# A change to a kernel

A Trainium2 kernel in raw Bass for eight cores. Each change is traced through the code before it is run; then its result is given, and at the end why.

## The inputs

From the reference program:

~~~python
kernel_name = 'mk_dlrm_tower_d1_rec_r8_030a97'
~~~

The reference program's inputs, by name, type and shape, before any split over the cores:

~~~text
dense_ctx: float32 [2048, 16]
ids: int32 [2048, 40]
tbl_0: float32 [12500, 32]
tbl_1: float32 [1250, 32]
tbl_2: float32 [12500, 32]
tbl_3: float32 [125000, 32]
tbl_4: float32 [1000, 32]
tbl_5: float32 [1250, 32]
tbl_6: float32 [12500, 32]
tbl_7: float32 [1250, 32]
tbl_8: float32 [125000, 32]
tbl_9: float32 [1000, 32]
tbl_10: float32 [1000, 32]
tbl_11: float32 [12500, 32]
tbl_12: float32 [1250, 32]
tbl_13: float32 [12500, 32]
tbl_14: float32 [1000, 32]
tbl_15: float32 [1250, 32]
tbl_16: float32 [1000, 32]
tbl_17: float32 [125000, 32]
tbl_18: float32 [12500, 32]
tbl_19: float32 [12500, 32]
tbl_20: float32 [12500, 32]
tbl_21: float32 [1250, 32]
tbl_22: float32 [12500, 32]
tbl_23: float32 [1000, 32]
tbl_24: float32 [1250, 32]
tbl_25: float32 [1250, 32]
tbl_26: float32 [1250, 32]
tbl_27: float32 [1000, 32]
tbl_28: float32 [12500, 32]
tbl_29: float32 [12500, 32]
tbl_30: float32 [12500, 32]
tbl_31: float32 [12500, 32]
tbl_32: float32 [1000, 32]
tbl_33: float32 [1000, 32]
tbl_34: float32 [12500, 32]
tbl_35: float32 [1000, 32]
tbl_36: float32 [12500, 32]
tbl_37: float32 [1250, 32]
tbl_38: float32 [1000, 32]
tbl_39: float32 [1000, 32]
W_top1: float32 [796, 512]
b_top1: float32 [512]
W_top2: float32 [512, 256]
b_top2: float32 [256]
W_top3: float32 [256, 1]
L0_rec_bilinear_matrices: float32 [780, 32, 32]
~~~

## The kernel

This version passes the check below. Parts that the changes do not touch are left out, as marked.

~~~python
from contextlib import ExitStack
import numpy as np
import concourse.bass as bass
from concourse import mybir
F32 = mybir.dt.float32
F32R = mybir.dt.float32r
I32 = mybir.dt.int32
ALU = mybir.AluOpType
ACT = mybir.ActivationFunctionType
AX = mybir.AxisListType
CORES = 8
NF = 40
E = 32
BATCH = 2048
B = BATCH // CORES
P = 128
TILES = B // P
NPAIR = NF * (NF - 1) // 2
DENSE = 16
H1, H2 = 512, 256
DIN = NPAIR + DENSE
BANK = 512
RUN = BANK // E
FAST = 256
M1, M2 = H1 // P, H2 // P
QUADS = P // E
DRING = 3
SRING = 3
TRING = 3
GMAX = 4
STACKS = 4
GROUPS = [(f, 4) for f in range(NF - 4, 0, -4)] + [(2, 2), (0, 2)]
NG = len(GROUPS)
CHUNKS = (16 * E,) * 5 + (64 * E, 51 * E)
NSEL = 5
UNIT = 2 * CHUNKS[0]
UNITS = NSEL * QUADS * CHUNKS[0] // UNIT
CUTS = 4
PIECES = [(c, n * x // cuts, n * (x + 1) // cuts)
          for c, n in enumerate(CHUNKS) for cuts in [1 if c < NSEL else CUTS] for x in range(cuts)]
NP = len(PIECES)
MLP = [("zt", 0)] + [("h1", m) for m in range(M1)] + [("h2", 0), ("y", 0)]
NMLP = len(MLP)
class Region:
    def __init__(self, b, j0=0, nj=0):
        self.b, self.j0, self.nj = b, j0, nj
        self.tail = b is None
        self.ii = [NF - 1] if self.tail else [2 * b, 2 * b + 1]
        self.n = NF // 2 if self.tail else 2 * nj
        self.kind = None
        self.z = self.w = None
        self.block = None
        self.off = None
    def runs(self):
        if self.tail:
            runs = [(NF - 1, a, min(RUN, self.n - a)) for a in range(0, self.n, RUN)]
        else:
            runs = [(i, x * self.nj, self.nj) for x, i in enumerate(self.ii)]
        return [(i, a * E, max(nj * E, FAST)) for i, a, nj in runs]
    def pairs(self):
        if self.tail:
            return [(NF - 1, j) for j in range(0, NF, 2)]
        return [(i, self.j0 + x + k) for x, i in enumerate(self.ii) for k in range(self.nj)]
class Plan:
    D_RUNS = (12, 15, 29, 31, 32)
    TAIL_AT = -11
    LATE_D = 2
    LOAD_AFTER = (-1, 0, -1, -1, 0, 1, -1, 0)
    TWO_SLOTS = 7
    POOL_BLK = (2, 3, 4)
    POOL_LEFT = (16, 16, 16)
    DVE_BLK = (0,)
    ACT_D = ((2,), (1, 2))
    ACT_PAIRS = 3
    URGENT = {"hi_w": -27.5, "lo_w": -11, "unit": 15, "save": 18, "hi": -7, "lo": 0, "tr": -34.5, "stack": -24,
              "mult": 28, "reduce": -36.5, "step": 0.5, "sum": 2, "bsum": -21, "mlp": 18.5, "mlp_save": -1,
              "pre": 13.5, "asum": -2}
    URGENT_LAST = {"hi_w": 32.5, "lo_w": -1, "unit": -5.5, "save": -22, "hi": -23.5, "lo": 2, "tr": -15,
                   "stack": -27.5, "mult": 8.5, "reduce": -4, "step": 2, "sum": 1, "bsum": -21, "mlp": 1,
                   "mlp_save": 6.5, "pre": -11.5, "asum": 3}
    NUDGE = {"step 62": -18, "sum 8 3": 15, "mlp 5 0": 12, "reduce 38": 12, "stack 1 6": 6, "hi 1 9": -6,
             "step 65": 6, "step 59": -3, "sum 7 14": -12, "sum 1 15": 6, "mult 53": -12, "lo_w 7": 6, "sum 3 16": -3}
    LOOK = 220
    ACT_FIXED, DVE_FIXED, SIGNAL, PASS = 60, 69, 350, 100
    GATHER_AT, GATHER = 7250, 1040
    LOAD_AT, LOAD = 4700, 730
    COPY_AT, COPY, COPY_AHEAD = 4510, 740, -11
    ACT_SUM = 214
    WARM = 34000
    def __init__(self):
# ... lines 91 to 122 left out
        self.ns = ns = len(steps)
        self.end = TILES * ns
        self.nblk = len(self.blk_n)
        self.blk_z = [sum(self.blk_n[:k]) for k in range(self.nblk)]
        self.blk_first = [min(s for s, r in enumerate(steps) if r.block == k) for k in range(self.nblk)]
        self.blk_last = [max(s for s, r in enumerate(steps) if r.block == k) for k in range(self.nblk)]
        self.blk_steps = [[s for s, r in enumerate(steps) if r.block == k] for k in range(self.nblk)]
        self.d_steps = [s for s, r in enumerate(steps) if r.kind == "D"]
        self.d_index = {s: k for k, s in enumerate(self.d_steps)}
        self.nd = len(self.d_steps)
        assert all(d < self.nd - self.LATE_D for d in self.ACT_D[-1])
        self.act_no = {g: x + 1 for x, g in enumerate(
            t * ns + self.d_steps[d] for t in range(TILES) for d in sorted(self.ACT_D[t]))}
        self.red_no = {g: x + 1 for x, g in enumerate(
            g for g in range(self.end) if (steps[g % ns].kind == "D" and g not in self.act_no) or
            (g >= (TILES - 1) * ns and steps[g % ns].block in self.DVE_BLK))}
        z = self.zd = sum(self.blk_n)
        late = self.d_steps[self.nd - self.LATE_D:]
# ... lines 141 to 161 left out
        for r in steps:
            for k, pr in enumerate(r.pairs()):
                self.rows[r.z + k] = pr
        self.w_pairs = [pr for r in steps for pr in r.pairs()]
        assert sorted((min(p), max(p)) for p in self.w_pairs) == [(i, j) for i in range(NF) for j in range(i + 1, NF)]
        self.pieces = [(u * UNIT, (u + 1) * UNIT, ("unit", u)) for u in range(UNITS)]
        self.chunk_at, a = [], 0
        for c, n in enumerate(CHUNKS):
            self.chunk_at.append(a)
            if c >= NSEL:
# ... lines 172 to 182 left out
        assert seen == len(self.pieces)
        of = {i: q for q, (f, n) in enumerate(GROUPS) for i in range(f, f + n)}
        self.x_need = [max(of[i] for i in r.ii) for r in steps]
        self.x_first = [min(s for s, r in enumerate(steps) if not r.tail and any(of[i] == q for i in r.ii))
                        for q in range(NG)]
        self.x_last = [max(s for s, r in enumerate(steps) if any(of[i] == q for i in r.ii)) for q in range(NG)]
        self.load_first = {}
        for q in range(NG):
            uses = [s for s, r in enumerate(steps) if any(of[j] == q for _, j in r.pairs())]
            self.load_first.setdefault(min(uses), []).append(q)
        self.rows_left = [E] * (TILES * self.nblk)
        for b, left in zip(self.POOL_BLK, self.POOL_LEFT):
            self.rows_left[self.nblk + b] = left
        for b in self.DVE_BLK:
            self.rows_left[(TILES - 1) * self.nblk + b] = 1
        counts = {"zt": self.kz, "h1": self.kc, "h2": M1 * M2, "y": M2}
        self.mlp_count = [counts[what] for what, _ in MLP]
        self.plan_orders()
    def plan_orders(self):
        steps, ns, nblk, end = self.steps, self.ns, self.nblk, self.end
        U = self.URGENT
        def gathered(t, q):
            f, n = GROUPS[q]
            return self.GATHER_AT + self.GATHER * (t * NF + NF - f)
        loaded = [self.LOAD_AT + self.LOAD * x for x in range(NSEL)]
        at = loaded[-1]
        for x in range(NSEL, NP):
            q = self.LOAD_AFTER[x - NSEL]
            at = max(at, gathered(0, q) if q >= 0 else 0) + self.LOAD
            loaded.append(at)
        done = {}
        copied = {}
        def when(what):
            kind = what[0]
            if kind == "gathered":
                return gathered(*what[1:])
            if kind == "loaded":
                return loaded[what[1]]
# ... lines 221 to 230 left out
            if kind == "added":
                if what not in done:
# ... lines 233 to 237 left out
                    if None in x:
                        return None
                    done[what] = max(x + [gathered(TILES - 1, NG - 1) - 1500]) + 150 + 2.1 * E // 2 * steps[g % ns].n
                return done[what]
            return done.get(what)
        self.pool_steps = [(TILES - 1) * ns + s for b in self.POOL_BLK for s in self.blk_steps[b]]
        def act(n):
            return n / 1.2 + self.ACT_FIXED
        def dve(n):
            return n / 0.96 + self.DVE_FIXED
        need = [(min(s for s, w in enumerate(self.w_need) if ("unit", u) in w)) for u in range(UNITS)]
        need_w = [need[PIECES[x][0] * (UNITS // NSEL)] if x < NSEL else
                  min(s for s, w in enumerate(self.w_need) if ("copy", PIECES[x][0], 0) in w) - self.COPY_AHEAD
                  for x in range(NP)]
        kinds = {}
        def add(kind, what, engines, waits, urgency, t=0):
            lead = (self.URGENT_LAST if t else U)[kind] + self.NUDGE.get(" ".join(map(str, what)), 0)
            kinds.setdefault(kind, []).append((what, engines, waits, urgency + lead))
        for x, (c, lo, hi) in enumerate(PIECES):
            add("hi_w", ("hi_w", x), {"act": act(hi - lo) + 40}, [("loaded", x)], need_w[x])
            add("lo_w", ("lo_w", x), {"dve": dve(hi - lo)}, [("hi_w", x)], need_w[x])
        for u in range(UNITS):
            add("unit", ("unit", u), {"pe": 4 * 216}, [("lo_w", u // (UNITS // NSEL))], need[u])
            add("save", ("save", u), {"act": act(UNIT), "dve": dve(UNIT)}, [("unit", u)], need[u])
        for t in range(TILES):
            for q, (f, n) in enumerate(GROUPS):
                g, k = t * ns + self.x_first[q], t * NG + q
                old = [("tr",) + divmod(k - SRING, NG)] if k >= SRING else []
                add("hi", ("hi", t, q), {"act": act(n * E) + 40}, [("gathered", t, q)] + old, g, t)
                add("lo", ("lo", t, q), {"dve": dve(n * E)}, [("hi", t, q)], g, t)
                free = [("unit", UNITS - 1)] if f < 2 * QUADS and not t else []
# ... lines 269 to 272 left out
        def summed(g):
            if g not in self.act_no:
                return ("reduce", g)
            n = steps[g % ns].n
            return ("asum", g, (n - 1) // self.ACT_PAIRS * self.ACT_PAIRS)
        for g in range(end):
# ... lines 279 to 285 left out
            if r.kind == "D":
# ... lines 287 to 289 left out
                else:
                    waits += [("lo_w", x) for x in range(NSEL)]
            elif s == self.blk_first[r.block]:
                k = t * nblk + r.block
                if k == 1:
                    waits.append(("copied", NSEL, QUADS - 1))
                elif k > 1:
                    waits.append(("sum", k - 2, self.rows_left[k - 2] - 1))
            add("mult", ("mult", g), {"dve": dve(r.n * E)}, waits, g, t)
# ... lines 299 to 301 left out
            if g in self.red_no:
                add("reduce", ("reduce", g), {"dve": dve(r.n * E)}, [("mult", g)], g, t)
        for k in range(TILES * nblk - 1):
            t, b = divmod(k, nblk)
            rows = self.rows_left[k]
            by = (k + 2) // nblk * ns + self.blk_first[(k + 2) % nblk] if k + 2 < TILES * nblk else end
            for e in range(rows):
                last = t * ns + self.blk_last[b]
# ... lines 310 to 313 left out
            add("bsum", ("bsum", k), {"act": act(P)}, [("sum", k, rows - 1)], by, t)
        for x, (what, m) in enumerate(MLP):
            g = ns + U["mlp"] * (x + 1) / len(MLP)
            for c in range(self.mlp_count[x]):
# ... lines 318 to 327 left out
        for c in range(nblk - 1):
            add("pre", ("pre", c), {"pe": 2 * M1 * self.PASS}, [("bsum", (TILES - 1) * nblk + c)], end + c)
        free = {"act": 4700, "dve": 1000, "pe": 5000}
        self.order = {e: [] for e in free}
        self.slot, self.before = {}, {}
# ... lines 333 to 337 left out
        def slot_of(what):
            best = None
            for x in slots:
                t = 0 if used[x] is None else when(("save" if used[x][0] == "unit" else "mult", used[x][1]))
                if t is not None and (best is None or t < best[0]):
                    best = (t, x)
            return best
        while any(head[k] < len(v) for k, v in kinds.items()):
            found = {}
            for kind, work in kinds.items():
# ... lines 348 to 356 left out
                else:
                    if kind in ("unit", "step"):
# ... lines 359 to 361 left out
                        ready = max(ready, best[0])
                    if kind == "tr" or (kind == "mlp" and what[2] == 0):
                        if side_stage is not None:
                            continue
# ... lines 366 to 388 left out
            head[kind] += 1
            if kind in ("unit", "step"):
                if what == ("step", end - self.TWO_SLOTS):
                    mine = slot_of(what)[1]
                    self.free_slot = min((x for x in slots if x != mine), key=lambda x: used[x][1])
                    self.free_after = used[self.free_slot][1]
                    slots.remove(self.free_slot)
                x = slot_of(what)[1]
                self.slot[what], self.before[what] = x, used[x]
                used[x] = what
            if kind == "tr":
                side = ("stack",) + what[1:]
            if kind == "mlp":
                x, c = what[1:]
                side, side_stage = ("mlp_save", x), (None if c == self.mlp_count[x] - 1 else x)
def build_tower(nc, args, out, plan):
    steps, ns, nd, nblk = plan.steps, plan.ns, plan.nd, plan.nblk
    kc, kz = plan.kc, plan.kz
    ndmax = max(r.n for r in steps if r.kind == "D")
    tables = [args[f"tbl_{f}"] for f in range(NF)]
    ids, dense = args["ids"], args["dense_ctx"]
    out_rows = out.rearrange("(t b) o -> t (o b)", b=P)
    last = TILES - 1
    with ExitStack() as ctx:
        def sb(name, shape, dt=F32):
            return ctx.enter_context(nc.sbuf_tensor(name, shape, dt))
        def psum(name, shape, dt=F32):
            return ctx.enter_context(nc.psum_tensor(name, shape, dt))
        def sem(name):
            return ctx.enter_context(nc.semaphore(name))
        w_stack = sb("w_stack", [P, NPAIR * E], F32R)
        x_stack = sb("x_stack", [P, (NF + GMAX) * P], F32R)
        prod_blk = [sb(f"prod_blk{k}", [P, E * P]) for k in range(2)]
        prod_d = sb("prod_d", [P, DRING, ndmax * E])
        emb = [sb(f"emb{t}", [P, NF * E]) for t in range(TILES)]
        split = sb("split", [P, SRING, GMAX, 2, E])
        idx = [sb(f"idx{t}", [P, NF], I32) for t in range(TILES)]
        z = [sb(f"z{t}", [P, plan.nz]) for t in range(TILES)]
        zt = [sb(f"zt{t}", [P, kc, P]) for t in range(TILES)]
        h1t = sb("h1t", [P, M1, P])
        h2t = sb("h2t", [P, M2, P])
        y_row = [sb(f"y_row{t}", [1, P]) for t in range(TILES)]
        w1 = sb("w1", [P, kc, H1])
        w2 = sb("w2", [P, M1, H2])
        w3 = sb("w3", [P, M2])
        b1 = sb("b1", [P, M1])
        b2 = sb("b2", [P, M2])
        ident = sb("ident", [P, P])
        t_ps = psum("t_ps", [P, TRING, 2 * BANK])
        side_ps = psum("side_ps", [P, BANK])
        sum_ps = psum("sum_ps", [P, BANK])[:, 0:P]
        sel_zero = sem("sel_zero")
        sel_ready = sem("sel_ready")
        piece_in = [sem(f"piece_in{x}") for x in range(NP)]
        piece_hi = [sem(f"piece_hi{x}") for x in range(NP)]
        piece_split = [sem(f"piece_split{x}") for x in range(NP)]
        unit_made = sem("unit_made")
        unit_saved = [sem(f"unit_saved{u}") for u in range(UNITS)]
        copied = {c: [sem(f"copied{c}_{q}") for q in range(QUADS)] for c in range(NSEL, len(CHUNKS))}
        ident_in = sem("ident_in")
        w1_in = sem("w1_in")
        consts_in = sem("consts_in")
        idx_in = [sem(f"idx_in{t}") for t in range(TILES)]
        dense_in = sem("dense_in")
        gathered = [[sem(f"gathered{t}_{q}") for q in range(NG)] for t in range(TILES)]
        hi_done = sem("hi_done")
        lo_done = sem("lo_done")
        stack_tr = sem("stack_tr")
        stack_ready = sem("stack_ready")
        t_ready = sem("t_ready")
        prod_done = sem("prod_done")
        dsum_done = sem("dsum_done")
        bsum_done = sem("bsum_done")
        bsum_saved = sem("bsum_saved")
        mlp_done = sem("mlp_done")
        mlp_saved = sem("mlp_saved")
        z_end_tr = sem("z_end_tr")
        z_end_saved = sem("z_end_saved")
        h1_end_done = sem("h1_end_done")
        h1_end_act = sem("h1_end_act")
        h1_end_dve = sem("h1_end_dve")
        h2_end_done = sem("h2_end_done")
        h2_end_act = sem("h2_end_act")
        h2_end_dve = sem("h2_end_dve")
        act_summed = sem("act_summed")
        pool_added = sem("pool_added")
        pool_summed = sem("pool_summed")
        y_end_done = sem("y_end_done")
        y_end_saved = sem("y_end_saved")
        y_stored = sem("y_stored")
        raw, hi_part, lo_part = [], [], []
        spare = [prod_d[:].rearrange("p k n -> p (k n)"), emb[last][:, :]]
        n = CHUNKS[0]
        room = [(a, k) for a in spare for k in range(a.shape[1] // n)]
        tail = plan.chunk_at[-1]
        assert len(room) >= NSEL and tail + 2 * NSEL * n <= NPAIR * E
        for c in range(NSEL):
            a, k = room[c]
            raw.append(a[:, k * n:(k + 1) * n])
            hi_part.append(w_stack[:, tail + 2 * c * n:tail + (2 * c + 1) * n])
            lo_part.append(w_stack[:, tail + (2 * c + 1) * n:tail + (2 * c + 2) * n])
        for c, a in ((NSEL, prod_blk[1][:, :]), (NSEL + 1, w1[:].rearrange("p k n -> p (k n)"))):
            n = CHUNKS[c]
            raw.append(a[:, 0:n])
            lo_part.append(a[:, 0:n].bitcast(F32R))
            hi_part.append(a[:, n:2 * n].bitcast(F32R))
        sel = x_stack[:, 0:2 * QUADS * P].rearrange("p (q h m) -> p q h m", h=2, m=P)
        def rows_of(t, q):
            f, n = GROUPS[q]
            return emb[t][:, f * E:(f + n) * E].rearrange("p (f e) -> p f e", e=E)
        def split_of(t, q):
            return split[:, (t * NG + q) % SRING, 0:GROUPS[q][1], :, :]
        def pairs_of(r, t, slot):
            if r.tail:
                xj = emb[t][:, :].rearrange("p (b two e) -> p b two e", two=2, e=E)[:, :, 0, :]
                return t_ps[:, slot, 0:r.n * E].rearrange("p (n e) -> p n e", e=E), xj
            w = emb[t][:, r.j0 * E:(r.j0 + r.nj) * E]
            xj = bass.AP(w.tensor, w.offset, [list(w.ap[0]), [E, 2], [E, r.nj], [1, E]])
            tv = t_ps[:, slot, :].rearrange("p (two n e) -> p two n e", two=2, e=E)
            return tv[:, :, 0:r.nj, :], xj
        def blk_view(k):
            return prod_blk[k % 2][:, :].rearrange("p (e n) -> p e n", n=P)
        def blk_z(k):
            b = k - last * nblk
            return emb[0][:, b * P:b * P + plan.blk_n[b]]
        def x_col(i, t):
            return (i + (GMAX if i >= NF - GMAX and t == 1 else 0)) * P
        h1_end = [t_ps[:, plan.free_slot, x * BANK:x * BANK + M1 // 2 * P] for x in range(2)]
        busy = [x for x in range(TRING) if x != plan.free_slot]
        h2_end = [t_ps[:, busy[0], x * BANK:x * BANK + P] for x in range(M2)]
        y_end = t_ps[0:1, busy[1], 0:P]
        block = ctx.enter_context(nc.Block())
        @block.sync
        def _(sp):
            def load_piece(x):
                c, a, b = PIECES[x]
                sp.dma_start(raw[c][:, a:b], args[f"w_chunk{c}"][:, a:b]).then_inc(piece_in[x], 16)
            def copy_chunk(c):
                for x, (of, _, _) in enumerate(PIECES):
                    if of == c:
                        sp.wait_ge(piece_split[x], 1)
                n = CHUNKS[c]
                for q in range(QUADS):
                    col = plan.chunk_at[c] + q * n
                    for quad in range(QUADS):
                        part = hi_part[c] if quad < QUADS // 2 else lo_part[c]
                        sp.dma_start(w_stack[quad * E:(quad + 1) * E, col:col + n].bitcast(F32),
                                     part[q * E:(q + 1) * E, :].bitcast(F32)).then_inc(copied[c][q], 16)
            sp.dma_start(idx[0][:, :], ids[0:P, :]).then_inc(idx_in[0], 16)
            for x in range(NSEL):
                load_piece(x)
            sp.dma_start(idx[1][:, :], ids[P:2 * P, :]).then_inc(idx_in[1], 16)
            for x in range(NSEL, NP):
                q = plan.LOAD_AFTER[x - NSEL]
                if q >= 0:
                    sp.wait_ge(gathered[0][q], 16 * GROUPS[q][1])
                load_piece(x)
            copy_chunk(NSEL)
            sp.wait_ge(unit_made, UNITS)
            copy_chunk(NSEL + 1)
            zc = plan.z_dense - plan.zd
            for t in range(TILES):
                sp.dma_start(z[t][:, zc:zc + DENSE], dense[t * P:(t + 1) * P, :]).then_inc(dense_in, 16)
            for q in range(QUADS):
                sp.wait_ge(copied[NSEL + 1][q], 16 * QUADS)
            for c, (a, m) in enumerate(plan.kchunks):
                sp.dma_start(w1[0:m, c, :], args["w1"][a:a + m, :]).then_inc(w1_in, 16)
            sp.dma_start(w2[:, :, :], args["W_top2"].rearrange("(k p) n -> p k n", p=P)).then_inc(consts_in, 16)
            sp.dma_start(w3[:, :], args["w3"]).then_inc(consts_in, 16)
            sp.dma_start(b1[:, :], args["b1"]).then_inc(consts_in, 16)
            sp.dma_start(b2[:, :], args["b2"]).then_inc(consts_in, 16)
        @block.gpsimd
        def _(pool):
            for t in range(TILES):
                pool.wait_ge(idx_in[t], 16)
                if t == last:
                    for c in range(NSEL):
                        pool.wait_ge(piece_split[c], 1)
                for q, (f0, n) in enumerate(GROUPS):
                    for f in range(f0 + n - 1, f0 - 1, -1):
                        pool.indirect_dma_start(
                            out=emb[t][:, f * E:(f + 1) * E], out_offset=None, in_=tables[f],
                            in_offset=bass.IndirectOffsetOnAxis(ap=idx[t][:, f:f + 1], axis=0),
                        ).then_inc(gathered[t][q], 16)
            adds = 0
            for b, left in zip(plan.POOL_BLK, plan.POOL_LEFT):
                blk = blk_view(last * nblk + b)
                for x in range(0, len(plan.blk_steps[b]), 2):
                    some = plan.blk_steps[b][x:x + 2]
                    h, mine = E // 2, {}
                    while h >= left:
                        for s in some:
                            a, n = steps[s].off, steps[s].n
                            if h == E // 2:
                                pool.wait_ge(prod_done, last * ns + s + 1)
                            else:
                                pool.wait_ge(pool_added, mine[s])
                            m = pool.tensor_tensor(blk[:, 0:h, a:a + n], blk[:, 0:h, a:a + n],
                                                   blk[:, h:2 * h, a:a + n], ALU.add)
                            if h == left:
                                m.then_inc(pool_summed, 1)
                            else:
                                m.then_inc(pool_added, 1)
                                adds += 1
                                mine[s] = adds
                        h //= 2
        @block.scalar
        def _(act):
            act.dma_start(ident[:, :], args["ident"]).then_inc(ident_in, 16)
            act.wait_ge(ident_in, 16)
            act.wait_ge(sel_zero, 1)
            of_quad = ident[:, :].rearrange("p (q m) -> p q m", m=E).unsqueeze(2).broadcast_to([P, QUADS, 2, E])
            for h in range(2):
                act.copy(sel[:, :, h, h * 64:h * 64 + 64].rearrange("p q (two m) -> p q two m", two=2),
                         of_quad).then_inc(sel_ready, 1)
            for what, *n in plan.order["act"]:
                if what == "hi_w":
                    x, = n
                    c, a, b = PIECES[x]
                    act.wait_ge(piece_in[x], 16)
                    act.copy(hi_part[c][:, a:b], raw[c][:, a:b]).then_inc(piece_hi[x], 1)
                elif what == "save":
                    u, = n
                    act.wait_ge(unit_made, u + 1)
                    act.copy(w_stack[:, u * UNIT:(u + 1) * UNIT],
                             t_ps[:, plan.slot["unit", u], 0:UNIT]).then_inc(unit_saved[u], 1)
                elif what == "hi":
                    t, q = n
                    k = t * NG + q
                    act.wait_ge(gathered[t][q], 16 * GROUPS[q][1])
                    if k >= SRING:
                        act.wait_ge(stack_tr, k - SRING + 1)
                    act.copy(split_of(t, q)[:, :, 0, :].bitcast(F32R), rows_of(t, q)).then_inc(hi_done, 1)
                elif what == "stack":
                    t, q = n
                    act.wait_ge(stack_tr, t * NG + q + 1)
                    f, fields = GROUPS[q]
                    a = x_col(f, t)
                    stacks = x_stack[:, a:a + fields * P].rearrange("k (f two b) -> k f two b", two=2, b=P)
                    for odd in range(2):
                        for half in range(2):
                            act.copy(stacks[64 * half:64 * half + 64, :, odd, :],
                                     side_ps[64 * odd:64 * odd + 64, 0:fields // 2 * P].rearrange(
                                         "k (f b) -> k f b", b=P)).then_inc(stack_ready, 1)
                elif what == "bsum":
                    k, = n
                    act.wait_ge(bsum_done, k + 1)
                    rows = plan.blk_n[k % nblk]
                    act.copy(zt[k // nblk][0:rows, k % nblk, :], sum_ps[0:rows, :]).then_inc(bsum_saved, 1)
                elif what == "asum":
                    g, lo = n
                    t, s = divmod(g, ns)
                    r = steps[s]
                    act.wait_ge(prod_done, g + 1)
                    for x in range(lo, min(r.n, lo + plan.ACT_PAIRS)):
                        pair = prod_d[:, (t * nd + plan.d_index[s]) % DRING, x * E:(x + 1) * E]
                        row = r.z - plan.zd + x
                        i = act.activation(pair, pair, ACT.Copy, accum_out=z[t][:, row:row + 1])
                    if x == r.n - 1:
                        i.then_inc(act_summed, 1)
                else:
                    x, = n
                    stage, m = MLP[x]
                    act.wait_ge(mlp_done, x + 1)
                    if stage == "zt":
                        for c in range(nblk, kc):
                            rows = plan.kchunks[c][1]
                            i = act.copy(zt[0][0:rows, c, :], side_ps[0:rows, (c - nblk) * P:(c - nblk + 1) * P])
                    elif stage == "h1":
                        i = act.activation(h1t[:, m, :], side_ps[:, 0:P], ACT.Relu, bias=b1[:, m:m + 1])
                    elif stage == "h2":
                        for m in range(M2):
                            i = act.activation(h2t[:, m, :], side_ps[:, m * P:(m + 1) * P], ACT.Relu,
                                               bias=b2[:, m:m + 1])
                    else:
                        i = act.copy(y_row[0][:, :], side_ps[0:1, 0:P])
                    i.then_inc(mlp_saved, 1)
                    if stage == "y":
                        act.wait_ge(mlp_saved, NMLP)
                        act.dma_start(out_rows[0:1, :], y_row[0][:, :]).then_inc(y_stored, 16)
            def save_z(c):
                rows = plan.kchunks[c][1]
                act.wait_ge(z_end_tr, c - nblk + 1)
                act.copy(zt[last][0:rows, c, :],
                         side_ps[0:rows, (c - nblk) * P:(c - nblk + 1) * P]).then_inc(z_end_saved, 1)
            save_z(nblk)
            act.wait_ge(bsum_done, TILES * nblk)
            n = plan.blk_n[nblk - 1]
            act.copy(zt[last][0:n, nblk - 1, :], sum_ps[0:n, :]).then_inc(bsum_saved, 1)
            save_z(nblk + 1)
            act.wait_ge(h1_end_done, 1)
            for m in range(M1 // 2):
                act.activation(h1t[:, m, :], h1_end[0][:, m * P:(m + 1) * P], ACT.Relu,
                               bias=b1[:, m:m + 1]).then_inc(h1_end_act, 1)
            act.wait_ge(h2_end_done, 1)
            act.activation(h2t[:, 0, :], h2_end[0], ACT.Relu, bias=b2[:, 0:1]).then_inc(h2_end_act, 1)
            act.wait_ge(y_end_done, 1)
            act.copy(y_row[last][:, :], y_end).then_inc(y_end_saved, 1)
            act.wait_ge(y_end_saved, 1)
            act.dma_start(out_rows[last:last + 1, :], y_row[last][:, :]).then_inc(y_stored, 16)
            act.wait_ge(y_stored, 16 * TILES)
        @block.vector
        def _(dve):
            dve.memset(sel.bitcast(F32), 0.0).then_inc(sel_zero, 1)
            def reduce(g):
                t, b = divmod(g, ns)
                r = steps[b]
                dve.wait_ge(prod_done, g + 1)
                if r.kind == "P":
                    k = t * nblk + r.block
                    part = prod_blk[k % 2][:, r.off * E:(r.off + r.n) * E].rearrange("p (n e) -> p n e", e=E)
                    dve.tensor_reduce(blk_z(k)[:, r.off:r.off + r.n], part, AX.X, ALU.add).then_inc(dsum_done, 1)
                    return
                k = plan.d_index[b]
                dve.tensor_reduce(z[t][:, r.z - plan.zd:r.z - plan.zd + r.n],
                                  prod_d[:, (t * nd + k) % DRING, 0:r.n * E].rearrange("p (n e) -> p n e", e=E),
                                  AX.X, ALU.add).then_inc(dsum_done, 1)
            for what, *n in plan.order["dve"]:
                if what == "lo_w":
                    x, = n
                    c, a, b = PIECES[x]
                    dve.wait_ge(piece_hi[x], 1)
                    dve.tensor_tensor(lo_part[c][:, a:b], raw[c][:, a:b], hi_part[c][:, a:b].bitcast(F32),
                                      ALU.subtract).then_inc(piece_split[x], 1)
                elif what == "save":
                    u, = n
                    dve.wait_ge(unit_made, u + 1)
                    dve.tensor_copy(w_stack[:, u * UNIT:(u + 1) * UNIT],
                                    t_ps[:, plan.slot["unit", u], 0:UNIT]).then_inc(unit_saved[u], 1)
                elif what == "lo":
                    t, q = n
                    dve.wait_ge(gathered[t][q], 16 * GROUPS[q][1])
                    dve.wait_ge(hi_done, t * NG + q + 1)
                    part = split_of(t, q)
                    dve.tensor_tensor(part[:, :, 1, :], rows_of(t, q), part[:, :, 0, :],
                                      ALU.subtract).then_inc(lo_done, 1)
                elif what == "reduce":
                    reduce(n[0])
                else:
                    g, = n
                    t, s = divmod(g, ns)
                    r = steps[s]
                    for q in plan.load_first.get(s, []):
                        dve.wait_ge(gathered[t][q], 16 * GROUPS[q][1])
                    dve.wait_ge(t_ready, g + 1)
                    tv, xj = pairs_of(r, t, plan.slot["step", g])
                    if r.kind == "P":
                        k = t * nblk + r.block
                        if s == plan.blk_first[r.block]:
                            if k == 1:
                                for q in range(QUADS):
                                    dve.wait_ge(copied[NSEL][q], 16 * QUADS)
                            elif k > 1:
                                dve.wait_ge(bsum_done, k - 1)
                        if g in plan.red_no:
                            dst = prod_blk[k % 2][:, r.off * E:(r.off + r.n) * E].rearrange(
                                "p (two n e) -> p two n e", two=2, e=E)
                        else:
                            dst = blk_view(k)[:, :, r.off:r.off + r.n].rearrange("p e (two n) -> p two n e", two=2)
                    else:
                        k = t * nd + plan.d_index[s]
                        if k == 0:
                            for c in range(NSEL):
                                dve.wait_ge(piece_split[c], 1)
                        if k >= DRING:
                            before, d = divmod(k - DRING, nd)
                            before = before * ns + plan.d_steps[d]
                            if before in plan.act_no:
                                dve.wait_ge(act_summed, plan.act_no[before])
                            else:
                                dve.wait_ge(dsum_done, plan.red_no[before])
                        dst = prod_d[:, k % DRING, 0:r.n * E]
                        if r.tail:
                            dst = dst.rearrange("p (n e) -> p n e", e=E)
                        else:
                            dst = dst.rearrange("p (two n e) -> p two n e", two=2, e=E)
                    dve.tensor_tensor(dst, tv, xj, ALU.mult).then_inc(prod_done, 1)
            dve.wait_ge(h1_end_done, 2)
            for m in range(M1 // 2, M1):
                dve.tensor_scalar(h1t[:, m, :], h1_end[1][:, (m - M1 // 2) * P:(m - M1 // 2 + 1) * P],
                                  b1[:, m:m + 1], 0.0, ALU.add, ALU.max).then_inc(h1_end_dve, 1)
            dve.wait_ge(h2_end_done, 2)
            dve.tensor_scalar(h2t[:, 1, :], h2_end[1], b2[:, 1:2], 0.0, ALU.add, ALU.max).then_inc(h2_end_dve, 1)
        @block.tensor
        def _(pe):
            pe.wait_ge(ident_in, 16)
            def sum_block(k, lo, hi):
                n = plan.blk_n[k % nblk]
                left = plan.rows_left[k]
                done = k // nblk * ns + plan.blk_last[k % nblk]
                if lo == 0:
                    if done in plan.red_no:
                        pe.wait_ge(dsum_done, plan.red_no[done])
                    elif left < E:
                        pe.wait_ge(pool_summed, sum(len(plan.blk_steps[x]) for x in plan.POOL_BLK if x <= k - nblk))
                    pe.wait_ge(prod_done, done + 1)
                    if k:
                        pe.wait_ge(bsum_saved, k)
                for e in range(lo, hi):
                    part = blk_z(k) if done in plan.red_no else blk_view(k)[:, e, 0:n]
                    m = pe.matmul(sum_ps[0:n, :], part, ident[:, :],
                                  start=(e == 0), stop=(e == left - 1), is_transpose=True)
                if hi == left:
                    m.then_inc(bsum_done, 1)
            def layer1_end(x, c):
                n = plan.kchunks[c][1]
                first, stop = x * M1 // 2, (x + 1) * M1 // 2
                for m in range(first, stop):
                    i = pe.matmul(h1_end[x][:, (m - first) * P:(m - first + 1) * P], w1[0:n, c, m * P:(m + 1) * P],
                                  zt[last][0:n, c, :], start=(c == 0 and m == first),
                                  stop=(c == kc - 1 and m == stop - 1))
                return i
            def wait_slot(what):
                if plan.before[what]:
                    kind, n = plan.before[what]
                    if kind == "unit":
                        pe.wait_ge(unit_saved[n], 1)
                    else:
                        pe.wait_ge(prod_done, n + 1)
            pe.wait_ge(sel_ready, 2)
            groups = stages = 0
            for what, *n in plan.order["pe"]:
                if what == "unit":
# ... lines 812 to 820 left out
                    m.then_inc(unit_made, 1)
                elif what == "tr":
                    t, q = n
                    pe.wait_ge(lo_done, t * NG + q + 1)
                    if groups:
                        pe.wait_ge(stack_ready, STACKS * groups)
                    if stages:
                        pe.wait_ge(mlp_saved, stages)
                    part = split_of(t, q)
                    for f in range(GROUPS[q][1] // 2):
                        m = pe.matmul(side_ps[:, f * P:(f + 1) * P],
                                      part[:, 2 * f:2 * f + 2, :, :].rearrange("p f h e -> p (f h e)"), ident[:, :],
                                      start=True, stop=True, is_transpose=True)
                    m.then_inc(stack_tr, 1)
                    groups += 1
                elif what == "step":
                    g, = n
                    t, s = divmod(g, ns)
                    r = steps[s]
                    if t == 0:
                        for kind, *w in plan.w_need[s]:
                            if kind == "unit":
                                pe.wait_ge(unit_saved[w[0]], 1)
                            else:
                                pe.wait_ge(copied[w[0]][w[1]], 16 * QUADS)
                    pe.wait_ge(stack_ready, STACKS * (t * NG + plan.x_need[s] + 1))
                    wait_slot(("step", g))
                    for x, (i, a, cols) in enumerate(r.runs()):
                        m = pe.matmul(t_ps[:, plan.slot["step", g], x * BANK:x * BANK + cols],
                                      x_stack[:, x_col(i, t):x_col(i, t) + P],
                                      w_stack[:, r.w * E + a:r.w * E + a + cols], start=True, stop=True)
                    m.then_inc(t_ready, 1)
                elif what == "sum":
                    k, e = n
                    sum_block(k, e, e + 1)
                elif what == "mlp":
                    x, c = n
                    stage, j = MLP[x]
                    if c == 0:
# ... lines 860 to 862 left out
                        if stage == "zt":
                            pe.wait_ge(dsum_done, sum(y < ns for y in plan.red_no))
                            if plan.ACT_D[0]:
                                pe.wait_ge(act_summed, len(plan.ACT_D[0]))
                            pe.wait_ge(dense_in, 16 * TILES)
                        if (stage, j) == ("h1", 0):
                            pe.wait_ge(w1_in, 16 * kc)
# ... lines 870 to 872 left out
                    if stage == "zt":
                        a, rows = plan.kchunks[nblk + c]
                        i = pe.matmul(side_ps[0:rows, c * P:(c + 1) * P], z[0][:, a - plan.zd:a - plan.zd + rows],
                                      ident[:, :], start=True, stop=True, is_transpose=True)
                    elif stage == "h1":
                        rows = plan.kchunks[c][1]
                        i = pe.matmul(side_ps[:, 0:P], w1[0:rows, c, j * P:(j + 1) * P],
                                      zt[0][0:rows, c, :], start=(c == 0), stop=(c == kc - 1))
                    elif stage == "h2":
                        m, k = divmod(c, M1)
                        i = pe.matmul(side_ps[:, m * P:(m + 1) * P], w2[:, k, m * P:(m + 1) * P],
# ... lines 884 to 895 left out
            def turn_z(c):
                a, n = plan.kchunks[c]
                pe.matmul(side_ps[0:n, (c - nblk) * P:(c - nblk + 1) * P], z[last][:, a - plan.zd:a - plan.zd + n],
                          ident[:, :], start=True, stop=True, is_transpose=True).then_inc(z_end_tr, 1)
            pe.wait_ge(mlp_saved, NMLP)
            pe.wait_ge(stack_ready, STACKS * TILES * NG)
            pe.wait_ge(dsum_done, sum(y < last * ns + plan.d_steps[nd - plan.LATE_D] for y in plan.red_no))
            if plan.act_no:
                pe.wait_ge(act_summed, len(plan.act_no))
            turn_z(nblk)
            sum_block(TILES * nblk - 1, 0, plan.rows_left[TILES * nblk - 1])
            pe.wait_ge(z_end_saved, 1)
            for x in range(2):
                layer1_end(x, nblk)
            pe.wait_ge(dsum_done, plan.red_no[last * ns + plan.d_steps[nd - 1]])
            turn_z(nblk + 1)
            pe.wait_ge(bsum_saved, TILES * nblk)
            for x in range(2):
                layer1_end(x, nblk - 1)
            pe.wait_ge(z_end_saved, 2)
            for x in range(2):
                layer1_end(x, nblk + 1).then_inc(h1_end_done, 1)
            pe.wait_ge(prod_done, TILES * ns)
            for k in range(M1):
                if k < M1 // 2:
# ... lines 921 to 932 left out
def kernel(**inputs):
# ... lines 934 to 936 left out
    def number(i, j):
        i, j = min(i, j), max(i, j)
        return i * (2 * NF - i - 1) // 2 + (j - i - 1)
# ... lines 940 to 942 left out
    w_bil = w_bil.transpose(1, 0, 2).reshape(E, NPAIR * E)
    w1_rows = [NPAIR + k - plan.z_dense if r is None else number(*r) for k, r in enumerate(plan.rows)]
    host = {
        "dense_ctx": np.asarray(inputs["dense_ctx"]),
# ... lines 947 to 953 left out
    }
    for c, n in enumerate(CHUNKS):
        a = plan.chunk_at[c]
        host[f"w_chunk{c}"] = w_bil[:, a:a + QUADS * n].reshape(E, QUADS, n).transpose(1, 0, 2).reshape(P, n)
# ... lines 958 to 962 left out
    for name, a in host.items():
# ... lines 964 to 966 left out
        args[name] = nc.dram_tensor(f"in_{name}", shape, mybir.dt.from_np(a.dtype), kind="ExternalInput").ap()
    out = nc.dram_tensor("out_y", (B, 1), F32, kind="ExternalOutput").ap()
# ... lines 969 to 978 left out
~~~

## The check

Each version is built for the chip and then run in the instruction-level simulator with its race detector on. The run must end, and the outputs must be finite and agree with the reference within bounds. A version can fail by a data race, a semaphore race, a deadlock, NaN or inf, wrong values, a read of memory that it has not written, or a refusal by the build. The simulator fills memory that was never written with NaN and refuses most reads of bytes that still belong to an earlier tile.

## Change 1, to the kernel above

~~~diff
--- before.py
+++ after.py
@@ -450,7 +450,7 @@
         consts_in = sem("consts_in")
         idx_in = [sem(f"idx_in{t}") for t in range(TILES)]
         dense_in = sem("dense_in")
-        gathered = [[sem(f"gathered{t}_{q}") for q in range(NG)] for t in range(TILES)]
+        gathered = [[[sem(f"gathered{t}_{q}_{h}") for h in range(2)] for q in range(NG)] for t in range(TILES)]
         hi_done = sem("hi_done")
         lo_done = sem("lo_done")
         stack_tr = sem("stack_tr")
@@ -541,7 +541,8 @@
             for x in range(NSEL, NP):
                 q = plan.LOAD_AFTER[x - NSEL]
                 if q >= 0:
-                    sp.wait_ge(gathered[0][q], 16 * GROUPS[q][1])
+                    for h in range(2):
+                        sp.wait_ge(gathered[0][q][h], 16 * GROUPS[q][1] // 2)
                 load_piece(x)
             copy_chunk(NSEL)
             sp.wait_ge(unit_made, UNITS)
@@ -565,11 +566,16 @@
                     for c in range(NSEL):
                         pool.wait_ge(piece_split[c], 1)
                 for q, (f0, n) in enumerate(GROUPS):
-                    for f in range(f0 + n - 1, f0 - 1, -1):
+                    for x, f in enumerate(range(f0 + n - 1, f0 - 1, -1)):
+                        if x >= 2:
+                            pool.wait_ge(gathered[t][q][x % 2], 16 * (x // 2))
+                        elif t or q:
+                            before_t, before_q = (t, q - 1) if q else (t - 1, NG - 1)
+                            pool.wait_ge(gathered[before_t][before_q][x], 16 * GROUPS[before_q][1] // 2)
                         pool.indirect_dma_start(
                             out=emb[t][:, f * E:(f + 1) * E], out_offset=None, in_=tables[f],
                             in_offset=bass.IndirectOffsetOnAxis(ap=idx[t][:, f:f + 1], axis=0),
-                        ).then_inc(gathered[t][q], 16)
+                        ).then_inc(gathered[t][q][x % 2], 16)
             adds = 0
             for b, left in zip(plan.POOL_BLK, plan.POOL_LEFT):
                 blk = blk_view(last * nblk + b)
@@ -615,7 +621,8 @@
                 elif what == "hi":
                     t, q = n
                     k = t * NG + q
-                    act.wait_ge(gathered[t][q], 16 * GROUPS[q][1])
+                    for h in range(2):
+                        act.wait_ge(gathered[t][q][h], 16 * GROUPS[q][1] // 2)
                     if k >= SRING:
                         act.wait_ge(stack_tr, k - SRING + 1)
                     act.copy(split_of(t, q)[:, :, 0, :].bitcast(F32R), rows_of(t, q)).then_inc(hi_done, 1)
@@ -717,7 +724,8 @@
                                     t_ps[:, plan.slot["unit", u], 0:UNIT]).then_inc(unit_saved[u], 1)
                 elif what == "lo":
                     t, q = n
-                    dve.wait_ge(gathered[t][q], 16 * GROUPS[q][1])
+                    for h in range(2):
+                        dve.wait_ge(gathered[t][q][h], 16 * GROUPS[q][1] // 2)
                     dve.wait_ge(hi_done, t * NG + q + 1)
                     part = split_of(t, q)
                     dve.tensor_tensor(part[:, :, 1, :], rows_of(t, q), part[:, :, 0, :],
@@ -729,7 +737,8 @@
                     t, s = divmod(g, ns)
                     r = steps[s]
                     for q in plan.load_first.get(s, []):
-                        dve.wait_ge(gathered[t][q], 16 * GROUPS[q][1])
+                        for h in range(2):
+                            dve.wait_ge(gathered[t][q][h], 16 * GROUPS[q][1] // 2)
                     dve.wait_ge(t_ready, g + 1)
                     tv, xj = pairs_of(r, t, plan.slot["step", g])
                     if r.kind == "P":
~~~

### Trace

1. The hunks in order.
 - Semaphore declaration: `gathered` grows from one semaphore per (t, q) to two, indexed by `h`.
 - `sync`: the wait before later pieces becomes two waits, each for `16 * GROUPS[q][1] // 2`.
 - `gpsimd`: the field loop gains an index `x`. It also gains a wait before gathers with `x >= 2`, a wait on the previous group for `x` of 0 and 1, and an increment on `gathered[t][q][x % 2]`.
 - `scalar`, "hi": the single wait becomes two.
 - `vector`, "lo": likewise.
 - `vector`, "step": likewise, inside the `load_first` loop.
 - No buffer, bank or operand shape changes.

2. Semaphore space.
 - `GROUPS` has f = 36, 32, ..., 4 (nine groups of 4) and then (2, 2) and (0, 2), so NG = 11. `gathered` goes from 22 to 44 semaphores.
 - The rest: `PIECES` has 5 + 2*4 = 13 entries, so the three piece lists take 39. `UNITS` = 5*4*512/1024 = 10 gives 10 for `unit_saved`. `copied` takes 8 and `idx_in` 2.
 - The single names are `sel_zero`, `sel_ready`, `unit_made`, `ident_in`, `w1_in`, `consts_in` and `dense_in` (7), the eleven from `hi_done` to `mlp_saved`, the eight end-stage ones from `z_end_tr` to `h2_end_dve`, and six from `act_summed` to `y_stored`.
 - The total is 44 + 39 + 10 + 8 + 2 + 7 + 11 + 8 + 6 = 135. The Trainium skill's overview page gives 256 per core. The block's own use is not printed, and some of the 256 on the core are reserved, but 135 likely fits. The names `gathered{t}_{q}_{h}` are distinct.

3. Counts at the group's end. `16 * GROUPS[q][1] // 2` parses as (16*n)//2.
 - For n = 4 that is 32. x = 0 and 2 increment h = 0, and x = 1 and 3 increment h = 1, so each reaches 16 + 16 = 32.
 - For n = 2 the wait is 16. x = 0 goes to h = 0 and x = 1 to h = 1, so each reaches 16.
 - Every consumer waits on both halves at their final value, so all fields of the group have landed, as with 64 or 32 on the old single semaphore.

4. Pool trips by hand.
 - First, t = 0, q = 0: f = 39 (x = 0) has `t or q` false and so no wait; f = 38 (x = 1) likewise. f = 37 (x = 2) waits for `gathered[0][0][0]` >= 16*(2//2) = 16. f = 36 (x = 3) waits for `gathered[0][0][1]` >= 16.
 - Middle, t = 0, q = 5: x = 0 waits for `gathered[0][4][0]` >= 32 and x = 1 for `gathered[0][4][1]` >= 32. x = 2 and 3 wait for 16 on the group's own halves.
 - q = 10, n = 2: x = 0 and 1 wait for 32 on q = 9. `GROUPS[9]` is (2, 2), so n = 2 there and the figure 32 is wrong.

5. Correcting the last line of step 4: the code uses `GROUPS[before_q][1]`, which is 2 for q = 9, so the wait is 16*2//2 = 16, which both halves of q = 9 reach. For q = 9 itself, `before_q` is 8, the group (4, 4), and the wait is 32, which is reached. For t = 1, q = 0, the pair is (0, 10) with n = 2 and a wait of 16. Last trip, t = 1, q = 10: it waits for 16 on (1, 9). No threshold exceeds what its semaphore can reach.

6. Can the intermediate value 16 be met by a mixture of increments from two DMAs? The DMA page warns that two DMAs in flight on one semaphore can fill an intermediate count between them. On h = 0 of group q, x = 2 is issued only after x = 0 has posted all 16, by the same Pool queue's wait. So the 16 at that wait comes from x = 0 alone. The second increment of 16 starts only after the wait has passed. The final wait of 32 requires the full increments of both DMAs. Each semaphore therefore has at most one DMA in flight, which is stricter than before.

7. Can the added waits close a cycle? Pool's new waits are all on gathers it issued earlier: x - 2 in the group, or the previous group's halves.
 - At the x = 0 wait of group q, x = 0 and x = 2 of group q - 1 are both already issued; at the x = 1 wait, so are x = 1 and x = 3. A DMA's completion waits on no engine once issued.
 - The t = 1 preamble waits for `piece_split[c]`, c < 5, come after every t = 0 gather has been issued. This matters because `vector` and `scalar` may need t = 0 groups in their planned order before a `lo_w`. Those gathers need only `idx_in[0]` and one another.
 - `sync` waits on `gathered[0][q]` for q of 0 or 1 from `LOAD_AFTER`. It has already issued idx[0], pieces 0 to 4 and idx[1] by then, so Pool's needs do not sit behind that wait.
 - The gathers finish later than `GATHER_AT` assumes, but those figures only choose static orders and slots. Late gathers change no value in a wait.

8. Are any bytes read earlier than before?
 - "hi" reads `rows_of(t, q)` after both halves. "lo" waits on both halves and on `hi_done`. "step" waits on both halves of every group whose first use is s, and later steps follow on the same in-order vector program.
 - The tail's read of all even fields goes through `load_first` in the same way.
 - `emb[last]` also serves as `raw` room for chunks. The `piece_split` waits still precede the first gather into it.
 - `blk_z` writes `emb[0]` during the last tile, and none of its ordering waits were removed.
 - The wait removed in each hunk was on the single semaphore, and both of its successors stand in the same place.

9. Is any use of `gathered[t][q]` left in the old form? The printed uses are `sync`, `gpsimd`, "hi", "lo" and "step", and all of them are converted. The unprinted parts of `build_tower` lie in the tensor program, where printed waits reach the tables through `lo_done` and `t_ready`; those lines cannot be read here. The uses of `("gathered", t, q)` in the plan are tuples and not semaphores.

10. Names. In `gpsimd`, `x` is rebound by the later `for x in range(0, len(plan.blk_steps[b]), 2)`, and `h` there by `h, mine = E // 2, {}`; neither depends on an earlier value. In `sync`, the inner `h` leaves `x` and `q` intact for `load_piece(x)`. In "step", `h` is not used afterwards. The queue neighbours of the added Pool waits are gathers, whose operands are unchanged.

11. Weighing. The riskiest new access is the wait at 16 on a semaphore that later rises to 32. It is closed because `pool.wait_ge(gathered[t][q][x % 2], 16 * (x // 2))` stands before the second DMA on that semaphore is issued. The group-boundary threshold is closed by the use of `before_q` in `GROUPS[before_q][1]`. What remains is a reference in unprinted lines or a tighter semaphore budget, both unlikely. The forecast is that the version passes, with slower gathers.

Verdict before the run: it passes the check (chance of passing: 93 in 100).

### Result

The version passed the check. It also gave the right result on a Trainium2 chip.

## Why change 1 passed

A near version failed with a semaphore race:

~~~text
SemaphoreRace: Pool (I-140) waits for semaphore $166 gathered0_0 >= 16, which can be met by Pool (I-134) (incremented it to 16) and also by Pool (I-137) (incremented it to 32): on hardware the wait may pass after either.
~~~

From that version to this one (the hunks that bear on the fault; 4 others are left out):

~~~diff
--- before.py
+++ after.py
@@ -451,5 +451,5 @@
         idx_in = [sem(f"idx_in{t}") for t in range(TILES)]
         dense_in = sem("dense_in")
-        gathered = [[sem(f"gathered{t}_{q}") for q in range(NG)] for t in range(TILES)]
+        gathered = [[[sem(f"gathered{t}_{q}_{h}") for h in range(2)] for q in range(NG)] for t in range(TILES)]
         hi_done = sem("hi_done")
         lo_done = sem("lo_done")
@@ -568,12 +569,12 @@
                     for x, f in enumerate(range(f0 + n - 1, f0 - 1, -1)):
                         if x >= 2:
-                            pool.wait_ge(gathered[t][q], 16 * (x - 1))
+                            pool.wait_ge(gathered[t][q][x % 2], 16 * (x // 2))
                         elif t or q:
                             before_t, before_q = (t, q - 1) if q else (t - 1, NG - 1)
-                            pool.wait_ge(gathered[before_t][before_q], 16 * (GROUPS[before_q][1] - 1 + x))
+                            pool.wait_ge(gathered[before_t][before_q][x], 16 * GROUPS[before_q][1] // 2)
                         pool.indirect_dma_start(
                             out=emb[t][:, f * E:(f + 1) * E], out_offset=None, in_=tables[f],
                             in_offset=bass.IndirectOffsetOnAxis(ap=idx[t][:, f:f + 1], axis=0),
-                        ).then_inc(gathered[t][q], 16)
+                        ).then_inc(gathered[t][q][x % 2], 16)
             adds = 0
             for b, left in zip(plan.POOL_BLK, plan.POOL_LEFT):
~~~

The change could most easily have broken at the wait Pool makes before the third gather of a group, when two gathers can still be in flight.

The near version shows the fault. It counted all gathers of a group on `gathered[t][q]` and waited for `16 * (x - 1)`. At x = 2 that is 16, with x = 0 and x = 1 both issued. Either can bring the count to 16, so the wait does not say which landed. The message says so of `gathered0_0 >= 16`: I-134 or I-137 can meet it. They are likely the gathers x = 0 and x = 1, and I-140 likely carries x = 2's wait.

In this version `.then_inc(gathered[t][q][x % 2], 16)` gives neighbouring gathers different semaphores. `pool.wait_ge(gathered[t][q][x % 2], 16 * (x // 2))` lets the next gather on a semaphore start only after the earlier one's full 16. At x = 2 only x = 0 can have supplied it.

The group boundary is closed too, since each half is awaited at its final value: 32 for a group of four, 16 for a group of two.

The deciding rule, in the message and in the Trainium skill's DMA page: two DMAs in flight, with nothing ordering their increments, must not share a semaphore that is awaited at a count that takes in only one of them.

The trace in hindsight. The forecast was right. Step 6 decided it, and it names the very mixture that the near version's message reports.

False steps:
- Step 4, "x = 0 and 1 wait for 32 on q = 9": the value is 16 (step 5 corrects it).
- Step 7, "x = 0 and x = 2 of group q - 1 are both already issued": a group of two has no x = 2 or 3. Before q = 10, and before q = 0 of t = 1, only x = 0 and then x = 1 are awaited. No cycle follows.
- Step 8, "The wait removed in each hunk": the declaration and `gpsimd` hunks removed none.
- Step 9, "printed waits reach the tables through `lo_done` and `t_ready`": the tensor program raises `t_ready` and no printed line of it waits on it. No old use of `gathered` follows from that.

Step 9 left unprinted tensor lines open. The pass settles that for the simulator, and the chip run also gave the right result. "Slower gathers" in step 11 and "finish later" in step 7: no timing is shown.

To carry over. When a change makes a queue wait part-way through a series of DMAs, check for each intermediate count that every increment the wait does not count is ordered after the wait or after the increments it counts. One way is at most one DMA in flight per semaphore, with every earlier one on that semaphore already awaited in full.
